# A change to a kernel

A Trainium2 kernel in raw Bass. Each change is traced through the code before it is run; then its result is given, and at the end why.

## The inputs

From the reference program:

~~~python
kernel_name = 'mk_decoder_preln_d2_seqx_r8_0bf1c4'
~~~

The reference program's inputs, by name, type and shape:

~~~text
x: float32 [2, 512, 128]
ctx_1024: float32 [2, 77, 128]
L0_attn_Wq: float32 [128, 128]
L0_attn_Wk: float32 [128, 128]
L0_attn_Wv: float32 [128, 256]
L0_attn_Wg: float32 [128, 256]
L0_attn_gk_w1: float32 [128, 16]
L0_attn_gk_w2: float32 [16, 128]
L0_attn_gk_b: float32 [128]
L0_attn_Wo: float32 [256, 128]
L0_attn_rms_w: float32 [64]
L0_xattn_in_proj_weight: float32 [384, 128]
L0_xattn_in_proj_bias: float32 [384]
L0_xattn_out_w: float32 [128, 128]
L0_xattn_out_b: float32 [128]
L0_ffn_ln1_weight: float32 [128]
L0_ffn_ln1_bias: float32 [128]
L0_ffn_ln2_weight: float32 [128]
L0_ffn_ln2_bias: float32 [128]
L0_ffn_qkv_weight: float32 [192, 128]
L0_ffn_proj_weight: float32 [128, 128]
L0_ffn_router_weight: float32 [8, 128]
L0_ffn_moe_w1: float32 [8, 128, 256]
L0_ffn_moe_w2: float32 [8, 256, 128]
L1_attn_wq: float32 [128, 1024]
L1_attn_wk: float32 [128, 1024]
L1_attn_wv: float32 [128, 1024]
L1_attn_wo: float32 [1024, 128]
L1_attn_rel_bias: float32 [32, 16]
L1_xattn_w_sim: float32 [384]
L1_xattn_b_sim: float32 [1]
L1_xattn_W_qv: float32 [512, 128]
L1_xattn_b_qv: float32 [128]
L1_ffn_W_in: float32 [128, 512]
L1_ffn_b_in: float32 [512]
L1_ffn_W_out: float32 [512, 128]
L1_ffn_b_out: float32 [128]
~~~

## The kernel

This version passes the check below. Parts that the changes do not touch are left out, as marked.

~~~python
from contextlib import ExitStack
import numpy as np
# ... lines 3 to 8 stand in the diff
P = 128
NT = 8
NG = 2
TG = 4
TOK = NT * P
S = TG * P
# ... lines 15 to 19 left out
NC = TOK // CH
CB = S // CH
XH, XD, XS = 16, 8, 77
XN = XH * XS
XBANKS = ((0, 6), (6, 11), (11, 16))
NE, FF = 8, 256
# ... lines 26 to 37 stand in the diff
def offsets(parts):
    at, out = 0, {}
    for name, width in parts:
        out[name] = at
        at += width
    return out, at
ROW, NROW = offsets([("rms", GV), ("bv", P), ("out_b", P), ("b_qv", P), ("b_out", P), ("b_sim", 1)])
WA, NWA = offsets([("q", P), ("k", P), ("gk1", LR), ("vg", 2 * DV), ("o", 2 * P)])
WB, NWB = offsets([("in", 3 * P), ("out", P), ("ctxT", NG * XS), ("qkv", 192), ("proj", P), ("router", NE), ("qv", 4 * P)])
WC, NWC = offsets([("inT", F1), ("out", F1)])
CS, NCS = offsets([("ident", P), ("bd", DV), ("causal", CH), ("head16", XH), ("before", NE * NE)])
def build(nc, x, cols, rows, wa, gk2, wb, wc, ctx_rows, cst, onehot, rel_bias, w1, w2, twq, twk, twv, two, out, stages=6):
# ... lines 50 to 57 stand in the diff
        colp = sb("colp", [P, len(COLS)])
        rowp = sb("rowp", [P, NROW])
        wA = sb("wA", [P, NWA])
# ... lines 61 to 68 left out
        ones = sb("ones", [P, P])
# ... lines 70 to 74 left out
        X = sb("X", [P, NT, P])
# ... lines 76 to 78 left out
        YT = sb("YT", [P, TOK])
# ... lines 80 to 85 left out
        VX = sb("VX", [XS, NG, XH, XD + 1])
        w1s = [sb(f"w1s{u}", [P, FF]) for u in range(2)]
        w2s = [sb(f"w2s{u}", [P, 2, P]) for u in range(2)]
# ... lines 89 to 98 stand in the diff
            H1 = gla("H1", [LR, TOK])
            U = gla("U", [P, TOK])
            LA = gla("LA", [P, TOK])
            reset = gla("reset", [P, TOK])
            G = gla("G", [P, TOK])
            GC = gla("GC", [P, TOK])
            dG = gla("dG", [P, NC])
            E0 = gla("E0", [P, TOK])
# ... lines 107 to 127 left out
        with ExitStack() as held:
            def moe(name, shape):
                return held.enter_context(nc.sbuf_tensor(name, shape, F32))
# ... lines 131 to 143 left out
            ATT = moe("ATT", [P, TOK])
# ... lines 145 to 147 left out
            gs = moe("gs", [P, NT])
            cmpg = moe("cmpg", [P, NT, NE, NE])
            cmpe = moe("cmpe", [P, NT, NE, NE])
# ... lines 151 to 166 stand in the diff
        M = sb("M", [P, NT])
        AS = sb("AS", [P, TG, XS])
        asum = sb("asum", [P, TG])
        arec = sb("arec", [P, TG])
        AST = sb("AST", [XS, S])
        HQ = sb("HQ", [P, TOK])
        HP = sb("HP", [P, TOK])
# ... lines 174 to 190 left out
        ZT = sb("ZT", [P, TOK])
        HT = sb("HT", [P, FB, TOK])
        names = """ld_x ld_a ld_b ld_c ld_bias_in st_bias dve_c act_c pool_c konst_ready
            ln_var ln_rstd ln_y ln_tp ln_yt x_done
            qk_mm h1_mm h1_ready gl_mm u_ready l_ready g_ready e_ready kp_ready qs_ready kp_tp kpt_ready vg_mm vg_ready
            a_mm am_ready kv_mm st_ready o_mm ob_ready sq_ready ss_ready sr_ready og_ready ot_mm ot_ready go_mm
# ... lines 197 to 203 stand in the diff
        block = stack.enter_context(nc.Block())
        @block.sync
        def _(sp):
            xr = x.rearrange("(t p) d -> p t d", p=P)
            for g in range(NG):
                sp.dma_start(X[:, TG * g:TG * g + TG, :], xr[:, TG * g:TG * g + TG, :]).then_inc(sm["ld_x"], 16)
            sp.dma_start(cs[:, :], cst).then_inc(sm["ld_a"], 16)
            sp.dma_start(wA[:, :], wa).then_inc(sm["ld_a"], 16)
            sp.dma_start(wG2[:, :], gk2).then_inc(sm["ld_a"], 16)
            sp.dma_start(colp[:, :], cols).then_inc(sm["ld_a"], 16)
            sp.dma_start(rowp[:, :], bass.AP(tensor=rows.tensor, offset=rows.offset, ap=[[0, P], [1, NROW]])).then_inc(sm["ld_a"], 16)
            sp.dma_start(oh[:, :], onehot).then_inc(sm["ld_bias_in"], 16)
            sp.dma_start(relb[:, :], rel_bias).then_inc(sm["ld_bias_in"], 16)
            sp.dma_start(wB[:, :], wb).then_inc(sm["ld_b"], 16)
            sp.dma_start(ctxr[:, :, :], ctx_rows.rearrange("b s d -> s b d")).then_inc(sm["ld_b"], 16)
            sp.dma_start(wC[:, :], wc).then_inc(sm["ld_c"], 16)
            sp.wait_ge(sm["bias_ready"], 1)
            sp.dma_start(bias_dram, biasr[:, :].rearrange("h (o c) -> h o c", o=1).to_broadcast([TH, P, NREL])).then_inc(sm["st_bias"], 16)
            sp.wait_ge(sm["st_bias"], 16)
            sp.wait_ge(sm["x_done"], 2)
            sp.dma_start(band[:, :, :], bass.AP(tensor=bias_dram.tensor, offset=P - 1, ap=[[NREL - 1, P], [P * NREL, TH], [1, BAND]])).then_inc(sm["ld_band"], 16)
            if stages > 2:
                def expert(e, u):
                    sp.dma_start(w1s[u][:, :], w1[bass.ds(e, 1), :, :].rearrange("e p f -> p (e f)")).then_inc(sm[f"ew{u}"], 16)
                    sp.dma_start(w2s[u][:, :, :], w2[bass.ds(e, 1), :, :].rearrange("e (c p) d -> p (e c) d", p=P)).then_inc(sm[f"ew{u}"], 16)
                for u in range(2):
                    expert(u, u)
                with sp.Fori(1, NE // 2) as i:
                    for u in range(2):
                        sp.wait_ge(sm["hid_mm"], (i * 2 + u) * 4 - 4)
                        sp.wait_ge(sm["eo_mm"], (i * 2 + u) * 2 - 2)
                        expert(i * 2 + u, u)
            if stages > 3:
                def pair_qkv(pair, u):
# ... lines 238 to 255 stand in the diff
                sp.dma_start(outr[:, TG * g:TG * g + TG, :], X[:, TG * g:TG * g + TG, :]).then_inc(sm["ld_out"], 16)
            sp.wait_ge(sm["ld_b"], 32)
            sp.wait_ge(sm["ld_c"], 16)
            sp.wait_ge(sm["ld_band"], 16)
            sp.wait_ge(sm["ld_out"], 16 * NG)
        @block.gpsimd
        def _(pool):
# ... lines 263 to 267 left out
            gp = nc.gpsimd
            gp.memset(konst[:, 0:1], EPS).then_inc(sm["konst_ready"], 1)
            gp.memset(konst[:, 1:2], 1.0).then_inc(sm["konst_ready"], 1)
            gp.memset(reset[:, :], 1.0).then_inc(sm["konst_ready"], 1)
            pool.wait_ge(sm["konst_ready"], 3)
# ... lines 273 to 280 stand in the diff
                pool.wait_ge(sm["qs_ready"], g + 1)
                for h in range(GH):
                    r = slice(GK * h, GK * h + GK)
                    link(gp.tensor_copy(QX[r, TG * g:TG * g + TG, h, :], QS[r, S * g:S * g + S].rearrange("p (t c) -> p t c", c=P)))
            pool.wait_ge(sm["ld_a"], 80)
            for g in range(NG):
# ... lines 287 to 289 left out
                gp.tensor_tensor(v, v, rms, ALU.mult).then_inc(sm["sg_ready"], 1)
            for g in range(NG):
                pool.wait_ge(sm["ob_ready"], TG * g + TG)
                t = slice(TG * g, TG * g + TG)
                gp.tensor_tensor(SQ[:, t, :], OB[:, t, :], OB[:, t, :], ALU.mult).then_inc(sm["sq_ready"], 1)
            if stages > 1:
                pool.wait_ge(sm["kb_ready"], 1)
                for b in range(NG):
                    k = KB[:, b * XS:b * XS + XS].rearrange("p (o s) -> p o s", o=1).to_broadcast([P, XH, XS])
                    m = cs[:, CS["head16"]:CS["head16"] + XH].rearrange("p (h o) -> p h o", o=1).to_broadcast([P, XH, XS])
                    gp.tensor_tensor(KX[:, b, :, :], k, m, ALU.mult).then_inc(sm["kx_ready"], 1)
                for g in range(NG):
                    t = slice(TG * g, TG * g + TG)
                    pool.wait_ge(sm["x_done"], 2 + g - 1)
                    b = row("out_b").rearrange("p (o d) -> p o d", o=1).to_broadcast([P, TG, P])
                    gp.tensor_tensor(XB[:, t, :], X[:, t, :], b, ALU.add).then_inc(sm["xb_ready"], 1)
            if stages > 2:
                for t in range(TG):
# ... lines 308 to 310 left out
                    gp.tensor_copy(a, v).then_inc(sm["at_pool"], 1)
                for g in range(NG):
                    t = slice(TG * g, TG * g + TG)
                    pool.wait_ge(sm["h2_ready"], g + 1)
                    gp.tensor_tensor(X[:, t, :], X[:, t, :], H2[:, t, :], ALU.add).then_inc(sm["xh_ready"], 1)
            if stages > 3:
                def strips(pair, u):
                    for h in range(2):
                        src = band[:, bass.ds(pair * 2 + h, 1), :].rearrange("p o c -> p (o c)")
                        side = (STRIP - BAND) // 2
                        gp.tensor_copy(strip[u][:, h, side:side + BAND], src)
                        gp.tensor_copy(strip[u][:, h, 0:side], src[:, 0:1].to_broadcast([P, side]))
                        ins = gp.tensor_copy(strip[u][:, h, side + BAND:STRIP], src[:, BAND - 1:BAND].to_broadcast([P, side]))
                    ins.then_inc(sm[f"strip{u}"], 1)
                pool.wait_ge(sm["ld_band"], 16)
                for u in range(2):
# ... lines 327 to 333 stand in the diff
                    t = slice(TG * g, TG * g + TG)
                    pool.wait_ge(sm["x_done"], 8 + g - 1)
                    b = row("b_qv").rearrange("p (o d) -> p o d", o=1).to_broadcast([P, TG, P])
                    gp.tensor_tensor(XB[:, t, :], X[:, t, :], b, ALU.add).then_inc(sm["xb_ready"], 1)
            if stages > 5:
                for g in range(NG):
                    t = slice(TG * g, TG * g + TG)
                    pool.wait_ge(sm["x_done"], 10 + g - 1)
                    b = row("b_out").rearrange("p (o d) -> p o d", o=1).to_broadcast([P, TG, P])
                    gp.tensor_tensor(XB[:, t, :], X[:, t, :], b, ALU.add).then_inc(sm["xb_ready"], 1)
        @block.scalar
        def _(act):
# ... lines 346 to 352 left out
            def rstd_of(n, g):
# ... lines 354 to 356 left out
                sc.activation(rstd[:, t], lnv[:, t], ACT.Exp, scale=-0.5).then_inc(sm["ln_rstd"], 1)
# ... lines 358 to 366 left out
            act.wait_ge(sm["konst_ready"], KONST)
            act.wait_ge(sm["ld_a"], 80)
            act.wait_ge(sm["bias_mm"], 1)
            sc.copy(biasr[:, :], bank[0][0:TH, :]).then_inc(sm["bias_ready"], 1)
# ... lines 371 to 430 left out
            for i in range(NT):
                act.wait_ge(sm["px_sub"], i + 1)
                sc.activation(PX[:, i % 2, :, :], PX[:, i % 2, :, :], ACT.Exp, scale=XD ** -0.5).then_inc(sm["px_ready"], 1)
                for j in (0, 2):
                    act.wait_ge(sm["pt_mm"], 4 * i + j + 1)
                    sc.copy(PT[:, i % 2, 4 * j:4 * j + 4, :], bank[3][0:XS, :].rearrange("p (h c) -> p h c", c=P)).then_inc(sm["pt_act"], 1)
# ... lines 437 to 447 left out
            for i in range(NT):
                act.wait_ge(sm["qkv_mm"], i + 1)
                a = P if i < TG else 0
                sc.copy(QKV[:, i, a:192], bank[i % 4][:, a:192]).then_inc(sm["qkv_ready"], 1)
            act.wait_ge(sm["sc_ready"], 1)
            sc.activation(SC[:, :, :, :], SC[:, :, :, :], ACT.Exp, scale=XD ** -0.5).then_inc(sm["se_ready"], 1)
            for g in range(NG):
                act.wait_ge(sm["att_mm"], g + 1)
                sc.copy(ATT[:, S * g:S * g + S], bank[4 + g][:, :]).then_inc(sm["att_ready"], 1)
# ... lines 457 to 461 left out
            sc.activation(lg[:, :, :], lg[:, :, :], ACT.Exp).then_inc(sm["le_ready"], 1)
            with act.Fori(0, NE // 2) as i:
                for u in range(2):
                    act.wait_ge(sm["eo_mm"], i * 4)
                    for j in range(4):
                        fb, half = j // 2, j % 2
                        act.wait_ge(sm["hid_mm"], (i * 2 + u) * 4 + j + 1)
                        sc.activation(HID[u][:, fb, S * half:S * half + S], bank[(0, 1, 3, 4)[j]][:, :],
# ... lines 470 to 472 left out
            act.preload_act_table_set("natural_log_exp_and_others")
            for g in range(NG):
# ... lines 475 to 511 stand in the diff
            sc.activation(rowj[:, :], bank[0][0:1, 0:NG * XS], ACT.Identity, bias=row("b_sim", 1, 1)).then_inc(sm["rj_ready"], 1)
            for g in range(NG):
# ... lines 514 to 516 left out
            for g in range(NG):
                act.wait_ge(sm["as_sub"], g + 1)
                sc.activation(AS[:, :, :], AS[:, :, :], ACT.Exp).then_inc(sm["as_exp"], 1)
# ... lines 520 to 522 left out
                sc.copy(AST[:, :], bank[2][0:XS, :]).then_inc(sm["ast_ready"], 1)
                act.wait_ge(sm["nm_ready"], g + 1)
                sc.activation(eb[:, TG * g:TG * g + TG], M[:, TG * g:TG * g + TG], ACT.Exp, bias=nmb[:, g:g + 1]).then_inc(sm["eb_ready"], 1)
# ... lines 526 to 530 left out
            for g in range(NG):
                for j in range(FB):
                    n = 4 * g + j
                    act.wait_ge(sm["hm_mm"], n + 1)
                    sc.activation(HT[:, j, S * g:S * g + S], bank[n % 4][:, :], ACT.Gelu, bias=col(f"bin{j}"),
                                  scale=sgel[:, j:j + 1]).then_inc(sm["ht_ready"], 1)
        @block.tensor
        def _(pe):
            mm = nc.tensor.matmul
            def tr(out_, in_, n=P):
                return nc.tensor.transpose(out_, in_, ident[0:n, 0:n])
# ... lines 542 to 552 left out
            pe.wait_ge(sm["konst_ready"], KONST)
            mm(bank[0][0:TH, :], relb[:, :], oh[:, :], start=True, stop=True).then_inc(sm["bias_mm"], 1)
# ... lines 555 to 699 left out
            for i in range(NT):
# ... lines 701 to 705 left out
                mm(bank[i % 4][:, a:192], YT[:, P * i:P * i + P], wB_("qkv", 192 - a, a), start=True, stop=True).then_inc(sm["qkv_mm"], 1)
# ... lines 707 to 727 left out
            with pe.Fori(0, NE // 2) as i:
                for u in range(2):
                    pe.wait_ge(sm[f"ew{u}"], i * 32 + 32)
                    for j in range(4):
                        fb, half = j // 2, j % 2
# ... lines 733 to 735 left out
                for u in range(2):
                    for half in range(2):
                        pe.wait_ge(sm["gel_ready"], (i * 2 + u) * 4 + 4)
                        pe.wait_ge(sm["acc_ready"], i * 4 + (half + 1 if u else 0))
                        for t in range(TG):
                            for fb in range(2):
                                ins = mm(bank[5 + half][:, P * t:P * t + P], HID[u][:, fb, S * half + P * t:S * half + P * t + P],
                                         w2s[u][:, fb, :], start=(fb == 0), stop=(fb == 1))
                        ins.then_inc(sm["eo_mm"], 1)
# ... lines 745 to 832 stand in the diff
            norm_t(6, 5, Y)
            pe.wait_ge(sm["rj_ready"], 1)
# ... lines 835 to 842 left out
            for g in range(NG):
# ... lines 844 to 849 left out
                mm(bank[3][:, 0:1], ones[0:1, :], mrow[:, g:g + 1], start=True, stop=True).then_inc(sm["mb_mm"], 1)
# ... lines 851 to 909 left out
        def _(dve):
# ... lines 911 to 931 left out
            def residual(g, src, b, stage, mult=None):
                t = slice(TG * g, TG * g + TG)
                o = bank[b][:, :].rearrange("p (t c) -> p t c", c=P)
                if mult is None:
                    ins = vv.tensor_tensor(X[:, t, :], o, src[:, t, :], ALU.add)
                else:
                    ins = vv.scalar_tensor_tensor(X[:, t, :], o, mult, src[:, t, :], ALU.mult, ALU.add)
                ins.then_inc(sm["x_done"], 1)
# ... lines 940 to 1083 left out
            vv.tensor_tensor(AT[:, TG:NT, :], AT[:, TG:NT, :], A1[:, :, :], ALU.add).then_inc(sm["at_ready"], 1)
            for g in range(NG):
                t = slice(TG * g, TG * g + TG)
                dve.wait_ge(sm["pr_mm"], g + 1)
                vv.tensor_tensor(H2[:, t, :], bank[g][:, :].rearrange("p (t c) -> p t c", c=P), Y[:, t, :], ALU.add).then_inc(sm["h2_ready"], 1)
# ... lines 1089 to 1093 left out
            vv.tensor_tensor(lg[:, :, :], r3, b1(gm[:, :]), ALU.subtract).then_inc(sm["lg_ready"], 1)
# ... lines 1095 to 1109 left out
            with dve.Fori(0, NE // 2) as i:
                for u in range(2):
                    for half in range(2):
                        dve.wait_ge(sm["eo_mm"], (i * 2 + u) * 2 + half + 1)
                        dve.wait_ge(sm["acc_ready"], i * 4 + (half + 1 if u else 0))
                        for t in range(TG):
                            n = TG * half + t
                            ins = vv.scalar_tensor_tensor(X[:, n, :], bank[5 + half][:, P * t:P * t + P],
                                                          gate[:, i * 2 + u, n:n + 1], X[:, n, :], ALU.mult, ALU.add)
                        ins.then_inc(sm["acc_ready"], 1)
            dve.wait_ge(sm["acc_ready"], 2 * NE)
            dve.sem_inc(sm["x_done"], 2)
# ... lines 1122 to 1172 stand in the diff
            for g in range(NG):
                ins = vv.tensor_scalar(RH[:, g, :], wB[:, WB["ctxT"] + XS * g:WB["ctxT"] + XS * g + XS], col("ws3"), col("ws1"), ALU.mult, ALU.add)
            ins.then_inc(sm["rh_ready"], 1)
            norm(6, X, Y, lambda g: dve.wait_ge(sm["x_done"], 6 + g + 1))
            for g in range(NG):
                dve.wait_ge(sm["bs_mm"], g + 1)
                s3 = bank[g][:, 0:TG * XS].rearrange("p (t s) -> p t s", s=XS)
                vv.tensor_reduce(M[:, TG * g:TG * g + TG], s3, AX.X, ALU.max).then_inc(sm["m_ready"], 1)
# ... lines 1181 to 1183 left out
                vv.tensor_tensor(AS[:, :, :], s3, M[:, TG * g:TG * g + TG].rearrange("p (t o) -> p t o", o=1).to_broadcast([P, TG, XS]),
                                 ALU.subtract).then_inc(sm["as_sub"], 1)
                dve.wait_ge(sm["mt_mm"], g + 1)
                vv.tensor_reduce(mrow[:, g:g + 1], bank[4 + g][0:1, :], AX.X, ALU.max).then_inc(sm["mrow_ready"], 1)
# ... lines 1188 to 1197 left out
                vv.tensor_tensor(HP[:, c], HQ[:, c], YT[:, c], ALU.mult).then_inc(sm["hq_ready"], 1)
# ... lines 1199 to 1204 left out
                vv.scalar_tensor_tensor(W0[:, g, :], wB[:, qv + 3 * P:qv + 4 * P], hb[:, g:g + 1], wB[:, qv:qv + P], ALU.mult, ALU.add).then_inc(sm["w0_ready"], 1)
# ... lines 1206 to 1227 left out
            norm(7, X, Y, lambda g: dve.wait_ge(sm["x_done"], 8 + g + 1))
# ... lines 1229 to 1237 left out
            vv.tensor_reduce(amx[:, 0:1], Y[:, :, :].rearrange("p t d -> p (t d)"), AX.X, ALU.max, apply_absolute_value=True).then_inc(sm["ax_ready"], 1)
            steps(0, 4)
            vv.tensor_scalar(sgel[:, :], inw[:, 0:FB], inx[:, 0:1], None, ALU.mult).then_inc(sm["sc_x_ready"], 1)
            for g in range(NG):
                t = slice(TG * g, TG * g + TG)
                link(vv.tensor_scalar(Z[:, t, :], Y[:, t, :], scx[:, 0:1], MAGIC, ALU.mult, ALU.add))
                vv.tensor_scalar(Z[:, t, :], Z[:, t, :], MAGIC, 32767.0, ALU.subtract, ALU.min).then_inc(sm["zq_ready"], 1)
            for g in range(NG):
                dve.wait_ge(sm["zt_mm"], g + 1)
                vv.tensor_scalar(ZT[:, S * g:S * g + S], bank[6 + g][:, :], -32768.0, None, ALU.max).then_inc(sm["zt_ready"], 1)
# ... lines 1248 to 1252 left out
            vv.tensor_reduce(amx[:, 1:2], amxs[:, 0:NG * FB], AX.X, ALU.max).then_inc(sm["ax_ready"], 1)
            steps(1, 4)
            for g in range(NG):
                h = HT[:, :, S * g:S * g + S]
                link(vv.tensor_scalar(h, h, scx[:, 1:2], MAGIC, ALU.mult, ALU.add))
                link(vv.tensor_scalar(h, h, MAGIC, 32767.0, ALU.subtract, ALU.min))
                vv.tensor_scalar(h, h, -32768.0, None, ALU.max).then_inc(sm["hq2_ready"], 1)
            for g in range(NG):
# ... lines 1261 to 1300 stand in the diff
    return (rel > 0) * 16 + np.where(d < 8, d, large)
def constants():
    p = np.arange(P)[:, None]
    before = np.arange(NE)[None, :] < np.arange(NE)[:, None]
# ... lines 1305 to 1355 left out
~~~

## The check

Each version is built for the chip and then run in the instruction-level simulator with its race detector on. The run must end, and the outputs must be finite and agree with the reference within bounds. A version can fail by a data race, a semaphore race, a deadlock, NaN or inf, wrong values, a read of memory that it has not written, or a refusal by the build. The simulator fills memory that was never written with NaN and refuses most reads of bytes that still belong to an earlier tile.

## Change 1, to the kernel above

~~~diff
--- before.py
+++ after.py
@@ -3,6 +3,7 @@
 import concourse.bass as bass
 from concourse import mybir
 F32 = mybir.dt.float32
+F16 = mybir.dt.float16
 ALU = mybir.AluOpType
 ACT = mybir.ActivationFunctionType
 AX = mybir.AxisListType
@@ -26,12 +27,18 @@
 KVH = 4
 TH, TD = 16, 64
 PAIRS = TH // 2
+ROWS = 2 * NT
+BODY = 2 * ROWS
+LAG = 3
+PROJECTIONS = [(kind, b) for kind in "qkv" for b in range(NG)]
+JOBS = len(PROJECTIONS)
+STACK = 12 * 16
 STRIP = 2 * S - P
 NREL = 4 * P
 BAND = 3 * P
 F1 = 512
 FB = F1 // P
-KONST = 9
+KONST = 8
 MAGIC = 1.5 * 2.0 ** 23
 COLS = ["gk_b", "bq", "bk", "ln1w", "ln1b", "ln2w", "ln2b", "ws1", "ws2", "ws3", "bin0", "bin1", "bin2", "bin3"]
 COL = {n: i for i, n in enumerate(COLS)}
@@ -50,8 +57,8 @@
     bias_dram = nc.dram_tensor("bias_rows", [TH, P, NREL], F32, kind="Internal").ap()
     stack = ExitStack()
     with stack:
-        def sb(name, shape):
-            return stack.enter_context(nc.sbuf_tensor(name, shape, F32))
+        def sb(name, shape, dtype=F32):
+            return stack.enter_context(nc.sbuf_tensor(name, shape, dtype))
         def sem(name):
             return stack.enter_context(nc.semaphore(name))
         bank = [stack.enter_context(nc.psum_tensor(f"bank{i}", [P, 512], F32)) for i in range(8)]
@@ -89,10 +96,9 @@
         wqs = [sb(f"wqs{u}", [P, P]) for u in range(2)]
         wks = [sb(f"wks{u}", [P, P]) for u in range(2)]
         wvs = [sb(f"wvs{u}", [P, P]) for u in range(2)]
-        wos = [sb(f"wos{u}", [P, P]) for u in range(2)]
+        wos = [sb(f"wos{u}", [P, 2, P]) for u in range(2)]
         strip = [sb(f"strip{u}", [P, 2, STRIP]) for u in range(2)]
         biasr = sb("biasr", [TH, NREL])
-        zero = sb("zero", [P, 512])
         with ExitStack() as held:
             def gla(name, shape):
                 return held.enter_context(nc.sbuf_tensor(name, shape, F32))
@@ -151,16 +157,18 @@
             rank = moe("rank", [P, NT, NE])
             gate = moe("gate", [P, NE, NT])
             HID = [moe(f"HID{u}", [P, 2, TOK]) for u in range(2)]
-        TQ = [sb(f"TQ{u}", [P, TOK]) for u in range(2)]
-        TK = [sb(f"TK{u}", [P, TOK]) for u in range(2)]
-        TV = [sb(f"TV{u}", [P, NT, P]) for u in range(2)]
+        RAWQ = [sb(f"RAWQ{n}", [P, TOK], F16) for n in ("hi", "lo")]
+        RAWK = [sb(f"RAWK{n}", [P, TOK], F16) for n in ("hi", "lo")]
+        TQ = [sb(f"TQ{u}", [P, 2, TOK], F16) for u in range(2)]
+        TK = [[sb(f"TK{n}{u}", [P, 2, TOK], F16) for n in ("hi", "lo")] for u in range(2)]
+        TV = [sb(f"TV{u}", [P, NT, 2, 2, TD], F16) for u in range(2)]
         SN = sb("SN", [P, 2, 512])
         nmx = sb("nmx", [P, 2])
         PE_ = sb("PEX", [P, 2, 512])
         psm = sb("psm", [P, 4])
         rps = sb("rps", [P, 4])
-        PTT = sb("PTT", [P, 2, 4, P])
-        CXT = sb("CXT", [P, 2, P])
+        PT1 = sb("PT1", [P, 2, 512], F16)
+        PT2 = sb("PT2", [P, 2, 512], F16)
         CTT = sb("CTT", [P, 2, P])
         RH = sb("RH", [P, NG, XS])
         rowj = sb("rowj", [1, NG * XS])
@@ -197,7 +205,8 @@
             kv_x_mm kb_ready kx_ready vx_ready qt_mm qt_ready xb_ready s_mm px_sub px_ready pt_mm pt_act pt_dve xo_mm cx_ready ct_mm ct_ready co_mm
             qkv_mm qkv_ready sc_ready se_ready at_pool at_ready att_mm att_ready pr_mm h2_ready rt_mm lg_ready le_ready gate_ready xh_ready
             ew0 ew1 hid_mm gel_ready eo_mm acc_ready moe_done
-            bias_mm bias_ready tw0 tw1 ts_mm ttr_ready exp_ready tt_mm ptt_ready tpv_mm ctx_ready tx_mm tx_ready rps_ready ld_band strip0 strip1 pair0 pair1 ts0 ts1 sg_ready
+            bias_mm bias_ready tw0 tw1 ts0 ts1 ld_band strip0 strip1 sg_ready
+            pj_mm pj_hi pj_ready stack0 stack1 ts_mm ttr_ready exp_ready rps_ready tt_mm pt1_ready pt2_ready tpv_mm ctt_ready to_mm to_ready
             rh_ready rj_mm rj_ready bs_mm m_ready as_sub as_exp as_ready ast_mm ast_ready hq_mm hq_ready mt_mm mrow_ready mb_mm nm_ready eb_ready hb_mm hb_ready w0_ready f_mm
             wq_ready wqt_mm win_ready ax_ready ax_mm am_one ab_mm sc_x_ready zq_ready zt_mm zt_ready hm_mm ht_ready hx_ready hq2_ready fo_mm ld_out""".split()
         sm = {n: sem(n) for n in names}
@@ -238,18 +247,34 @@
                     for dst, src in ((wqs, twq), (wks, twk), (wvs, twv)):
                         sp.dma_start(dst[u][:, :], src[:, bass.ds(pair * P, P)]).then_inc(sm[f"tw{u}"], 16)
                 def pair_out(pair, u):
-                    sp.dma_start(wos[u][:, :], two[bass.ds(pair * P, P), :]).then_inc(sm[f"ts{u}"], 16)
+                    for h in range(2):
+                        src = two[bass.ds(pair * P + TD * h, TD), :]
+                        for half in (slice(0, TD), slice(TD, P)):
+                            sp.dma_start(wos[u][half, h, :], src).then_inc(sm[f"ts{u}"], 16)
+                def stack_pair(done, u):
+                    sp.wait_ge(sm["pj_ready"], done + 2)
+                    for h in range(2):
+                        rows = slice(TD * h, TD * h + TD)
+                        sp.dma_start(TQ[u][0:TD, h, :], RAWQ[0][rows, :]).then_inc(sm[f"stack{u}"], 16)
+                        sp.dma_start(TQ[u][TD:P, h, :], RAWQ[1][rows, :]).then_inc(sm[f"stack{u}"], 16)
+                    sp.wait_ge(sm["pj_ready"], done + 4)
+                    for h in range(2):
+                        rows = slice(TD * h, TD * h + TD)
+                        for n in range(2):
+                            for half in (slice(0, TD), slice(TD, P)):
+                                sp.dma_start(TK[u][n][half, h, :], RAWK[n][rows, :]).then_inc(sm[f"stack{u}"], 16)
                 for u in range(2):
                     pair_qkv(u, u)
                     pair_out(u, u)
+                stack_pair(0, 0)
+                stack_pair(JOBS, 1)
                 with sp.Fori(1, PAIRS // 2) as i:
-                    sp.wait_ge(sm["tx_mm"], i * 28 - 28 + 6)
-                    pair_qkv(i * 2, 0)
-                    sp.wait_ge(sm["tx_mm"], i * 28 - 28 + 6 + Tasks(False).ready_by_16)
-                    pair_qkv(i * 2 + 1, 1)
                     for u in range(2):
-                        sp.wait_ge(sm[f"pair{u}"], i)
+                        sp.wait_ge(sm["pj_mm"], (i * 2 + u - 1) * JOBS)
+                        pair_qkv(i * 2 + u, u)
+                        sp.wait_ge(sm["to_mm"], (i * 2 + u - 1) * ROWS + 1)
                         pair_out(i * 2 + u, u)
+                        stack_pair((i * 2 + u) * JOBS, u)
             outr = out.rearrange("(t p) d -> p t d", p=P)
             for g in range(NG):
                 sp.wait_ge(sm["x_done"], 2 * (stages - 1) + g + 1)
@@ -273,8 +298,7 @@
             gp.memset(reset[:, :].rearrange("p (c s) -> p c s", s=CH)[:, :, 0:1], 0.0).then_inc(sm["konst_ready"], 1)
             for tile, value in ((QX, 0.0), (AM, 0.0)):
                 gp.memset(tile[:, :, :, :], value).then_inc(sm["konst_ready"], 1)
-            for tile, value in ((ones, 1.0), (zero, 0.0)):
-                gp.memset(tile[:, :], value).then_inc(sm["konst_ready"], 1)
+            gp.memset(ones[:, :], 1.0).then_inc(sm["konst_ready"], 1)
             gp.memset(VX[:, :, :, :], 1.0).then_inc(sm["konst_ready"], 1)
             for g in range(NG):
                 pool.wait_ge(sm["konst_ready"], KONST)
@@ -327,7 +351,7 @@
                     strips(u, u)
                 with pool.Fori(1, PAIRS // 2) as i:
                     for u in range(2):
-                        pool.wait_ge(sm[f"pair{u}"], i)
+                        pool.wait_ge(sm["ttr_ready"], (i * 2 + u - 1) * ROWS)
                         strips(i * 2 + u, u)
             if stages > 4:
                 for g in range(NG):
@@ -475,37 +499,39 @@
                 rstd_of(5, g)
             for g in range(NG):
                 take_yt(4, g)
-            t5 = T5Order()
-            def t5_task(i, body, k):
-                kind, idx, u = body[k]
-                act.wait_ge(sm["tx_mm"], i + k + 1)
-                ins = {
-                    "q": lambda: sc.copy(TQ[u][:, S * idx:S * idx + S], bank[7][:, :]),
-                    "k": lambda: sc.copy(TK[u][:, S * idx:S * idx + S], bank[7][:, :]),
-                    "v": lambda: sc.copy(TV[u][:, TG * idx:TG * idx + TG, :], bank[7][:, :].rearrange("p (t c) -> p t c", c=P)),
-                    "c": lambda: sc.copy(CTT[:, idx % 2, :], bank[7][:, 0:P]),
-                }[kind]()
-                ins.then_inc(sm["tx_ready"], 1)
-            for k in range(6):
-                t5_task(0, t5.first, k)
-            def t5_body(i, last):
-                tasks = t5.tasks(last)
-                for r in range(t5.ROWS):
-                    n = i * 32 + r
+            def high_part(i, j, u):
+                kind, b = PROJECTIONS[j]
+                act.wait_ge(sm["pj_mm"], i + j + 1)
+                src, c = bank[6 + j % 2][:, :], slice(S * b, S * b + S)
+                if kind == "v":
+                    ins = sc.copy(TV[u][:, TG * b:TG * b + TG, :, 0, :], src.rearrange("p (t h d) -> p t h d", h=2, d=TD))
+                else:
+                    ins = sc.copy((RAWQ if kind == "q" else RAWK)[0][:, c], src)
+                ins.then_inc(sm["pj_hi"], 1)
+            for j in range(JOBS):
+                high_part(0, j, 0)
+            def t5_step(i, n, s, last):
+                if s >= 1 and (s <= BODY or not last):
+                    act.wait_ge(sm["tt_mm"], n)
+                    if s >= 3:
+                        act.wait_ge(sm["tpv_mm"], n - 2)
+                    sc.copy(PT1[:, (s - 1) % 2, :], bank[2 + (s - 1) % 2][:, :]).then_inc(sm["pt1_ready"], 1)
+                if s >= 2 and (s <= BODY + 1 or not last):
+                    act.wait_ge(sm["tpv_mm"], n - 1)
+                    if s >= 3:
+                        act.wait_ge(sm["to_mm"], n - 2)
+                    sc.copy(CTT[:, s % 2, :], bank[4][:, 0:P]).then_inc(sm["ctt_ready"], 1)
+                if s < BODY or not last:
                     act.wait_ge(sm["ttr_ready"], n + 1)
-                    act.wait_ge(sm["tt_mm"], n + 1)
-                    sc.activation(PE_[:, r % 2, :], SN[:, r % 2, :], ACT.Exp, bias=nmx[:, r % 2:r % 2 + 1], scale=-1.0,
-                                  accum_out=psm[:, r % 4:r % 4 + 1]).then_inc(sm["exp_ready"], 1)
-                    for k in tasks.at(r):
-                        t5_task(i * 28 + 6, tasks.order, k)
-                    act.wait_ge(sm["tt_mm"], n + 1 + 2)
-                    act.wait_ge(sm["tpv_mm"], n + 1)
-                    sc.copy(PTT[:, r % 2, :, :], bank[2 + r % 2][:, :].rearrange("p (t c) -> p t c", c=P)).then_inc(sm["ptt_ready"], 1)
-                for k in tasks.at(t5.ROWS):
-                    t5_task(i * 28 + 6, tasks.order, k)
-            with act.Fori(0, PAIRS // 2 - 1) as i:
-                t5_body(i, False)
-            t5_body(PAIRS // 2 - 1, True)
+                    sc.activation(PE_[:, s % 2, :], SN[:, s % 2, :], ACT.Exp, bias=nmx[:, s % 2:s % 2 + 1], scale=-1.0,
+                                  accum_out=psm[:, s % 4:s % 4 + 1]).then_inc(sm["exp_ready"], 1)
+                job = t5_job(s, last)
+                if job:
+                    j, u, following = job
+                    if j == 0:
+                        act.wait_ge(sm[f"stack{1 - u}"], (i + 1) * STACK)
+                    high_part((i * 2 + 1 + following) * JOBS, j, u)
+            t5_steps(act, t5_step)
             if stages == 4:
                 return
             act.wait_ge(sm["rj_mm"], 1)
@@ -745,88 +771,67 @@
             if stages == 3:
                 return
             norm_t(5, 4, Y)
-            t5 = T5Order()
-            acc = [bank[5], bank[6]]
             pe.wait_ge(sm["ln_yt"], 10)
-            for b in range(2):
-                mm(acc[b][:, :], zero[:, 0:P], zero[:, :], start=True, stop=True, skip_group_check=True)
-            def t5_task(i, body, k, pair_i):
-                kind, idx, u = body[k]
-                pe.wait_ge(sm["tx_ready"], i + k)
-                if kind == "q" and idx == 0:
-                    pe.wait_ge(sm[f"tw{u}"], pair_i * 48 + 48)
-                if kind == "q":
-                    ins = mm(bank[7][:, :], wqs[u][:, :], YT[:, S * idx:S * idx + S], start=True, stop=True)
-                elif kind == "k":
-                    ins = mm(bank[7][:, :], wks[u][:, :], YT[:, S * idx:S * idx + S], start=True, stop=True)
-                elif kind == "v":
+            def project(base, j, u):
+                kind, b = PROJECTIONS[j]
+                o = bank[6 + j % 2]
+                if kind == "v":
                     for t in range(TG):
-                        ins = mm(bank[7][:, P * t:P * t + P], YT[:, S * idx + P * t:S * idx + P * t + P], wvs[u][:, :], start=True, stop=True)
+                        ins = mm(o[:, P * t:P * t + P], YT[:, S * b + P * t:S * b + P * t + P], wvs[u][:, :], start=True, stop=True)
                 else:
-                    ins = tr(bank[7][:, 0:P], CXT[:, idx % 2, :])
-                ins.then_inc(sm["tx_mm"], 1)
-            for k in range(6):
-                t5_task(0, t5.first, k, 0)
-            def t5_body(i, last):
-                tasks = t5.tasks(last)
-                def scores(r):
-                    u, b, qt, h = t5.where(r)
-                    n = i * 32 + r
-                    if r % 16 == 0:
-                        if r == 0:
-                            pe.wait_ge(sm["tx_ready"], i * 28 + 6)
-                        else:
-                            pe.wait_ge(sm["tx_ready"], i * 28 + 6 + tasks.ready_by_16)
-                    pe.wait_ge(sm["ttr_ready"], n - 1 if r >= 2 else n - r)
-                    mm(bank[r % 2][:, :], TQ[u][TD * h:TD * h + TD, S * b + P * qt:S * b + P * qt + P],
-                       TK[u][TD * h:TD * h + TD, S * b:S * b + S], start=True, stop=True).then_inc(sm["ts_mm"], 1)
-                def pv(r):
-                    u, b, qt, h = t5.where(r)
-                    n = i * 32 + r
-                    pe.wait_ge(sm["ptt_ready"], n + 1)
-                    pe.wait_ge(sm["ctx_ready"], n)
+                    ins = mm(o[:, :], (wqs if kind == "q" else wks)[u][:, :], YT[:, S * b:S * b + S], start=True, stop=True)
+                ins.then_inc(sm["pj_mm"], 1)
+            pe.wait_ge(sm["tw0"], 48)
+            for j in range(JOBS):
+                if j >= 2:
+                    pe.wait_ge(sm["pj_ready"], j - 1)
+                project(0, j, 0)
+            pe.sem_inc(sm["to_mm"], 1)
+            def t5_step(i, n, s, last):
+                if s < BODY or not last:
+                    u, b, qt, h = where(s)
+                    if s % ROWS == 0:
+                        pe.wait_ge(sm[f"stack{u}"], (i + s // BODY + 1) * STACK)
+                    if s >= 2:
+                        pe.wait_ge(sm["ttr_ready"], n - 1)
+                    for part in range(2):
+                        ins = mm(bank[s % 2][:, :], TQ[u][:, h, S * b + P * qt:S * b + P * qt + P],
+                                 TK[u][part][:, h, S * b:S * b + S], start=(part == 0), stop=(part == 1))
+                    ins.then_inc(sm["ts_mm"], 1)
+                if s >= 1 and (s <= BODY or not last):
+                    r = s - 1
+                    pe.wait_ge(sm["exp_ready"], n)
+                    if s >= 3:
+                        pe.wait_ge(sm["pt2_ready"], n - 2)
                     for kt in range(TG):
-                        ins = mm(bank[4][:, 0:TD], PTT[:, r % 2, kt, :], TV[u][:, TG * b + kt, TD * h:TD * h + TD],
-                                 start=(kt == 0), stop=(kt == TG - 1))
+                        ins = tr(bank[2 + r % 2][:, P * kt:P * kt + P], PE_[:, r % 2, P * kt:P * kt + P])
+                    ins.then_inc(sm["tt_mm"], 1)
+                if s >= 3:
+                    r = s - 3
+                    u, b, qt, h = where(r)
+                    pe.wait_ge(sm["ctt_ready"], n - 2)
+                    pe.wait_ge(sm["to_ready"], n - 1)
+                    if r % ROWS == 0:
+                        pe.wait_ge(sm[f"ts{u}"], (i + 1) * 64)
+                    mm(bank[5][:, 0:P], CTT[:, (s - 1) % 2, :], wos[u][:, h, :], start=True, stop=True).then_inc(sm["to_mm"], 1)
+                if s >= 2 and (s <= BODY + 1 or not last):
+                    r = s - 2
+                    u, b, qt, h = where(r)
+                    for part, (pt, ready) in enumerate(((PT1, "pt1_ready"), (PT2, "pt2_ready"))):
+                        pe.wait_ge(sm[ready], n - 1)
+                        for kt in range(TG):
+                            ins = mm(bank[4][:, 0:P], TV[u][:, TG * b + kt, h, :, :].rearrange("p n d -> p (n d)"),
+                                     pt[:, r % 2, P * kt:P * kt + P], start=(part == 0 and kt == 0), stop=(part == 1 and kt == TG - 1))
                     ins.then_inc(sm["tpv_mm"], 1)
-                def out_proj(k):
-                    u, b, qt, h = t5.where(2 * k)
-                    pe.wait_ge(sm["tx_ready"], i * 28 + 6 + tasks.of_ctx(k) + 1)
-                    if k % 8 == 0:
-                        pe.wait_ge(sm[f"ts{u}"], i * 16 + 16)
-                    ins = mm(acc[b][:, P * qt:P * qt + P], CTT[:, k % 2, :], wos[u][:, :], start=False, stop=True, skip_group_check=True)
-                    if k % 8 == 7:
-                        ins.then_inc(sm[f"pair{u}"], 1)
-                scores(0)
-                for r in range(t5.ROWS + 1):
-                    if r + 1 < t5.ROWS:
-                        scores(r + 1)
-                    for k in tasks.at(r):
-                        kind, idx, u = tasks.order[k]
-                        if kind == "c":
-                            pe.wait_ge(sm["ctx_ready"], i * 32 + 2 * idx + 2)
-                        t5_task(i * 28 + 6, tasks.order, k, i + 1 if u == 0 else i)
-                    if r < t5.ROWS:
-                        n = i * 32 + r
-                        pe.wait_ge(sm["exp_ready"], n + 1)
-                        pe.wait_ge(sm["ptt_ready"], n - 1 if r >= 2 else n - r)
-                        for kt in range(TG):
-                            ins = tr(bank[2 + r % 2][:, P * kt:P * kt + P], PE_[:, r % 2, P * kt:P * kt + P])
-                        ins.then_inc(sm["tt_mm"], 1)
-                        if r >= 1:
-                            pv(r - 1)
-                            for k in tasks.out_at(r):
-                                out_proj(k)
-                    if r == t5.ROWS - 1:
-                        pv(r)
-                for k in tasks.out_at(t5.ROWS):
-                    out_proj(k)
-            pe.wait_ge(sm["tx_ready"], 0)
-            pe.sem_inc(sm["tt_mm"], 2)
-            pe.sem_inc(sm["tpv_mm"], 2)
-            with pe.Fori(0, PAIRS // 2 - 1) as i:
-                t5_body(i, False)
-            t5_body(PAIRS // 2 - 1, True)
+                job = t5_job(s, last)
+                if job:
+                    j, u, following = job
+                    if j == 0:
+                        pe.wait_ge(sm[f"tw{u}"], (i + following + 1) * 48)
+                    base = (i * 2 + 1 + following) * JOBS
+                    pe.wait_ge(sm["pj_ready"], base + j - 1)
+                    project(base, j, u)
+            t5_steps(pe, t5_step)
             if stages == 4:
                 return
             mm(bank[0][0:1, 0:NG * XS], col("ws2"), wB_("ctxT", NG * XS), start=True, stop=True).then_inc(sm["rj_mm"], 1)
@@ -1122,51 +1127,57 @@
             if stages == 3:
                 return
             norm(5, X, Y, lambda g: dve.wait_ge(sm["x_done"], 4 + g + 1))
-            t5 = T5Order()
-            def t5_body(i, last):
-                tasks = t5.tasks(last)
-                def add_max(r):
-                    u, b, qt, h = t5.where(r)
-                    n = i * 32 + r
+            def low_part(i, j, u):
+                kind, b = PROJECTIONS[j]
+                dve.wait_ge(sm["pj_hi"], i + j + 1)
+                src, c = bank[6 + j % 2][:, :], slice(S * b, S * b + S)
+                if kind == "v":
+                    hi, lo = (TV[u][:, TG * b:TG * b + TG, :, n, :] for n in range(2))
+                    src = src.rearrange("p (t h d) -> p t h d", h=2, d=TD)
+                else:
+                    hi, lo = (tile[:, c] for tile in (RAWQ if kind == "q" else RAWK))
+                vv.tensor_tensor(lo, src, hi, ALU.subtract).then_inc(sm["pj_ready"], 1)
+            for j in range(JOBS):
+                low_part(0, j, 0)
+            dve.sem_inc(sm["to_ready"], 2)
+            def t5_step(i, n, s, last):
+                if s < BODY or not last:
+                    u, b, qt, h = where(s)
+                    if s % ROWS == 0:
+                        dve.wait_ge(sm[f"strip{u}"], i + s // BODY + 1)
                     dve.wait_ge(sm["ts_mm"], n + 1)
-                    if r % 16 == 0:
-                        dve.wait_ge(sm[f"strip{u}"], i + 1)
-                    dve.wait_ge(sm["exp_ready"], n - 1 if r >= 2 else n - r)
-                    if r >= 2:
-                        inverse(r - 2)
-                    else:
-                        vv.memset(rps[:, 2 + r:3 + r], 0.0)
+                    if s >= 2:
+                        dve.wait_ge(sm["exp_ready"], n - 1)
+                        vv.reciprocal(rps[:, (s - 2) % 4:(s - 2) % 4 + 1], psm[:, (s - 2) % 4:(s - 2) % 4 + 1]).then_inc(sm["rps_ready"], 1)
                     c = P * (TG - 1 - qt)
-                    vv.tensor_tensor_reduce(out=SN[:, r % 2, :], in0=bank[r % 2][:, :], in1=strip[u][:, h, c:c + S], scale=-1.0,
+                    vv.tensor_tensor_reduce(out=SN[:, s % 2, :], in0=bank[s % 2][:, :], in1=strip[u][:, h, c:c + S], scale=-1.0,
                                             scalar=3.0e38, op0=ALU.add, op1=ALU.min,
-                                            accum_out=nmx[:, r % 2:r % 2 + 1]).then_inc(sm["ttr_ready"], 1)
-                def inverse(r):
-                    vv.reciprocal(rps[:, r % 2:r % 2 + 1], psm[:, r % 4:r % 4 + 1]).then_inc(sm["rps_ready"], 1)
-                def context(r):
-                    u, b, qt, h = t5.where(r)
-                    n = i * 32 + r
-                    k = r // 2
-                    dve.wait_ge(sm["tpv_mm"], n + 1 + 2)
-                    dve.wait_ge(sm["rps_ready"], n + 1)
-                    if h == 0:
-                        dve.wait_ge(sm["tx_mm"], i * 28 + 6 + (tasks.of_ctx(k - 2) + 1 if k >= 2 else 0))
-                    vv.tensor_scalar(CXT[:, k % 2, TD * h:TD * h + TD], bank[4][:, 0:TD], rps[:, r % 2:r % 2 + 1], None,
-                                     ALU.mult).then_inc(sm["ctx_ready"], 1)
-                for r in range(t5.ROWS):
-                    add_max(r)
-                    if r >= 2:
-                        context(r - 2)
-                for r in (t5.ROWS - 2, t5.ROWS - 1):
-                    dve.wait_ge(sm["exp_ready"], i * 32 + r + 1)
-                    inverse(r)
-                    context(r)
-            with dve.Fori(0, PAIRS // 2 - 1) as i:
-                t5_body(i, False)
-            t5_body(PAIRS // 2 - 1, True)
-            for u in range(2):
-                dve.wait_ge(sm[f"pair{u}"], PAIRS // 2)
-            for g in range(NG):
-                residual(g, X, 5 + g, 3)
+                                            accum_out=nmx[:, s % 2:s % 2 + 1]).then_inc(sm["ttr_ready"], 1)
+                elif s <= BODY + 1:
+                    dve.wait_ge(sm["exp_ready"], n - 1)
+                    vv.reciprocal(rps[:, (s - 2) % 4:(s - 2) % 4 + 1], psm[:, (s - 2) % 4:(s - 2) % 4 + 1]).then_inc(sm["rps_ready"], 1)
+                if s >= 3:
+                    r = s - 3
+                    u, b, qt, h = where(r)
+                    dve.wait_ge(sm["to_mm"], n - 1)
+                    dve.wait_ge(sm["rps_ready"], n - 2)
+                    dve.wait_ge(sm["to_ready"], n - 1)
+                    x_tile = X[:, TG * b + qt, :]
+                    vv.scalar_tensor_tensor(x_tile, bank[5][:, 0:P], rps[:, r % 4:r % 4 + 1], x_tile,
+                                            ALU.mult, ALU.add).then_inc(sm["to_ready"], 1)
+                if s >= 1 and (s <= BODY or not last):
+                    r = s - 1
+                    dve.wait_ge(sm["pt1_ready"], n)
+                    if s >= 3:
+                        dve.wait_ge(sm["tpv_mm"], n - 2)
+                    vv.tensor_tensor(PT2[:, r % 2, :], bank[2 + r % 2][:, :], PT1[:, r % 2, :], ALU.subtract).then_inc(sm["pt2_ready"], 1)
+                job = t5_job(s, last)
+                if job:
+                    j, u, following = job
+                    low_part((i * 2 + 1 + following) * JOBS, j, u)
+            t5_steps(dve, t5_step)
+            dve.wait_ge(sm["to_ready"], TH * NT + 2)
+            dve.sem_inc(sm["x_done"], 2)
             if stages == 4:
                 return
             dve.wait_ge(sm["ld_b"], 32)
@@ -1261,40 +1272,24 @@
                 dve.wait_ge(sm["fo_mm"], g + 1)
                 dve.wait_ge(sm["xb_ready"], 4 + g + 1)
                 residual(g, XB, 6 + g, 5, inx[:, 1:2])
-class T5Order:
-    ROWS = 32
-    first = [("q", 0, 0), ("k", 0, 0), ("v", 0, 0), ("q", 1, 0), ("k", 1, 0), ("v", 1, 0)]
-    @staticmethod
-    def where(r):
-        return r // 16, r // 8 % 2, r // 2 % 4, r % 2
-    def tasks(self, last):
-        return Tasks(last)
-class Tasks:
-    def __init__(self, last):
-        self.rows = {}
-        self.order = []
-        proj = {2 * n + 1: (kind, b, 1) for n, (kind, b, _) in enumerate(T5Order.first)}
-        if not last:
-            proj |= {17 + 2 * n: (kind, b, 0) for n, (kind, b, _) in enumerate(T5Order.first)}
-        for r in range(T5Order.ROWS + 1):
-            jobs = []
-            if r in proj:
-                jobs.append(proj[r])
-            if (r % 2 == 0 and r >= 4):
-                jobs.append(("c", (r - 4) // 2, 0))
-            if r == T5Order.ROWS:
-                jobs.append(("c", 15, 0))
-            self.rows[r] = list(range(len(self.order), len(self.order) + len(jobs)))
-            self.order += jobs
-        self.ready_by_16 = 1 + max(k for k, (kind, _, u) in enumerate(self.order) if u == 1)
-    def at(self, r):
-        return self.rows[r]
-    def of_ctx(self, k):
-        return self.order.index(("c", k, 0))
-    def out_at(self, r):
-        if r == T5Order.ROWS:
-            return [14, 15]
-        return [(r - 5) // 2] if r % 2 and r >= 5 else []
+def where(r):
+    r = r % BODY
+    return r // ROWS, r // (2 * TG) % NG, r // 2 % TG, r % 2
+def t5_steps(engine, step):
+    for s in range(LAG):
+        step(0, s, s, False)
+    with engine.Fori(0, PAIRS // 2 - 1) as i:
+        for s in range(LAG, LAG + BODY):
+            step(i, i * BODY + s, s, False)
+    i = PAIRS // 2 - 1
+    for s in range(LAG, LAG + BODY):
+        step(i, i * BODY + s, s, True)
+def t5_job(s, last):
+    for u, first, following in ((1, LAG, 0), (0, LAG + ROWS, 1)):
+        j, odd = divmod(s - first, 2)
+        if 0 <= j < JOBS and not odd and not (last and following):
+            return j, u, following
+    return None
 def rel_bucket(rel):
     d = np.abs(rel)
     large = 8 + sum((d * d >= 64 * 2 ** k).astype(np.int64) for k in range(1, 8))
~~~

### Trace

**Step 1. Hunks in order.**
- F16 is added. New constants are ROWS=16, BODY=32, LAG=3, JOBS=6, STACK=192. KONST goes from 9 to 8.
- `sb` takes a dtype. `wos` becomes [P,2,P] and `zero` goes.
- T5 tiles: RAWQ/RAWK hi/lo are new. TQ, TK, TV become F16. PT1/PT2 replace PTT and CXT is gone.
- Semaphores: pj_*, stack*, pt1/pt2, ctt, to_* replace tx_*, pair*, ptt and ctx.
- SP gets `stack_pair` and new loop waits. Pool loses one memset and its strip wait changes.
- ACT, PE and DVE T5 bodies are rewritten over banks 0-1 (scores), 2-3 (transposes), 4 (PV), 5 (output), 6-7 (projections).
- T5Order is replaced by `where`, `t5_steps`, `t5_job`.

**Step 2. Counts.** The konst increments are 3, then reset 4, QX and AM 6, ones 7, VX 8, which equals KONST. `stack_pair` issues 4 TQ and 8 TK DMAs, 12*16=192=STACK. `pair_out` issues 4 DMAs, 64, matching `(i + 1) * 64`. pj_mm gains 6 per pair. Rows are 16 per pair, 128 in all, so to_ready ends at 128+2=130=`TH * NT + 2`.

**Step 3. Schedule coverage.** The prologue is s=0,1,2. Each trip is s=3..34, with s=32..34 being rows 0..2 of the next pair; n=32i+s keeps parity and mod 4. In the last trip scores stop at 31, transposes at s=32, PV at s=33, output at s=34 (row 31). Every row occurs once at each stage. `t5_job` gives u=1 jobs at s=3,5,..,13 and u=0 jobs at 19,..,29, the latter not in the last trip. That makes pairs 1..7 once each, pair 0 coming from the prologue.

**Step 4. Projections, banks 6/7.** Job base+j waits `pj_ready` ≥ base+j-1, meaning job base+j-2 is finished in the same bank. DVE reads only after `pj_hi`, so ACT and DVE never share the bank. Does the high part of the next pair overwrite RAWQ while DMAs read it? At j==0 ACT waits `stack{1-u}` ≥ (i+1)*192: for pair 1, stack0≥192; for pair 2, stack1≥192; for pair 3 (i=1), stack0≥384. DVE's low part follows pj_hi. No overlap.

**Step 5. SP reuse and deadlock.** For pair p=2i+u, SP waits pj_mm ≥ 6(p-1), so pair p-2 has finished with wqs[u]. It then waits to_mm ≥ 16(p-1)+1, where 1 is the seeded increment, so rows of pair p-2 are through wos[u] and TQ/TK[u] (scores precede output on PE, whose matmuls complete in order).
Trip by hand: stack_pair(6,1) needs pj_ready 10, met at s=9. Pair 2's weights then load, needed at s=19 as tw0≥96. to_mm≥17 comes with row 15 at s=18. Pair 2's q and k jobs run at s=19..25, before s=32 wants stack0≥384. Pair 3 weights wait pj_mm≥12, long met; to_mm≥33 comes with row 31 at s=34, and its jobs start at n=35. The last trip is the same with no u=0 jobs. Nothing waits backwards.
Could a wait on stack or tw be met by a later batch? stack0's second batch needs to_mm 17, which needs PE and ACT past their 192 waits; tw0's next batch needs the pj_mm that follows the wait. No.

**Step 6. Scores and exp.** PE writes bank s%2 after ttr_ready≥n-1, i.e. row n-2 read. DVE waits exp_ready≥n-1 before rewriting SN and nmx slots. ACT rewrites PE_ slot s%2 after tt_mm≥n in the same step, which covers row n-2. psm slot n%4 was consumed by the reciprocal of row n-4, which DVE ran before the ttr(n) that ACT awaits. The reciprocal of row n-2 awaits exp_ready≥n-1; in the tail s=32,33 cover rows 30,31.

**Step 7. Transposes and PT.** PE waits pt2_ready≥n-2 before rewriting the bank of row n-3. DVE subtracts only after pt1_ready≥n, so ACT's read of that bank is over. PT1 and PT2 slots await tpv_mm≥n-2. PV waits both pt semaphores at n-1.
Does PV see TV? At s=2 there is no direct wait on pj_ready≥6. But pt1_ready comes from ACT after all its prologue high parts, and pt2_ready from DVE after all low parts. Pair 1's v parts are at s=11,13 and first read at s=18. It holds through those counts. Overwriting TV[0] at s=27 follows PV of row 15 at s=17, via pj_mm.

**Step 8. PV and output.** PV at s writes bank 4 after the same step's ctt_ready≥n-2 wait (row n-3 copied). ACT writes CTT[s%2] after to_mm≥n-2, row n-4 with the seed. PE reads CTT[(s-1)%2], the slot where row s-3 was put at step s-1. Bank 5 is rewritten after to_ready≥n-1: at n=3 this is 2, the seed. DVE reads after to_mm≥n-1, rps_ready≥n-2 and its own previous to_ready, which also covers X for h=0 then h=1.

**Step 9. Wait cycle inside a step.** PE(s) needs exp of row n-1, ctt of row n-3, to_ready of row n-4, pt of row n-2, all produced at step s-1. ACT(s) needs tt and tpv from PE(s), then ttr(n). DVE(s) needs scores(n), output(n-3) from PE(s), then pt1(n-1) from ACT(s), issued before ACT's wait for ttr(n). Job waits come last on all three. No cycle.

**Step 10. Arithmetic.** TQ holds qhi over qlo; TK[n] repeats k part n in both halves, so two matmuls sum (qhi+qlo)(khi+klo). TV columns (n d) give vhi and vlo contexts on 128 partitions, and wos repeats its 64 rows, so the product adds them. PT1+PT2 rebuild P. Scaling by rps per query partition is right as output rows are queries. Residues of order 2^-22 are far below ordinary tolerance.

**Step 11. Operand legality and layout.** Matmul operands are F16 with F16, or fp32 with fp32 (CTT, wos, PE_ with ident). PSUM writes are fp32 matmuls only. Each DVE op has at most one PSUM tensor input. The v views are [P,4,2,64], with t and h mergeable. DMAs keep dtype; starts at partition 64 are fine.

**Step 12. Neighbours.** Strip reuse waits ttr_ready≥16(p-1), DVE waits strip{u} at i+1 or i+2. `x_done` gets +2 after to_ready≥130, giving 8, as norm 6 and Pool expect. X is rewritten from s=3, after norm 5 has produced YT (ln_yt≥10 gates PE). Bank 0 and 1 users later on PE follow exp of row 31; banks 2-4 are released through pt2 and ctt.

**Step 13. Space.** Change per partition: -2048 +1024 +8192 (TK) +8192 (RAW) -5120 +4096 = +14336. The T5 tiles come after the `held` scopes and reuse their space, so they count against the larger of these. The full sum lies in omitted lines and cannot be formed. Unseen uses of `zero` likewise.

**Step 14. Weighing.** No fault emerges. The riskiest new access is stacking DMAs reading RAWQ/RAWK beside the next pair's high parts, closed by `act.wait_ge(sm[f"stack{1 - u}"], (i + 1) * STACK)`. The leftover risk is SBUF space. The forecast is a pass.

Verdict before the run: it passes the check (chance of passing: 83 in 100).

### Result

The version passed the check.

## Why change 1 passed

A near version failed with a data race:

~~~text
PsumBankConflict: PSUM bank conflict (core 0): PE WRITE(bank5) and the earlier DVE READ(bank5) both use PSUM bank 5, partitions 0-31, and nothing orders them: the earlier instruction is DVE instruction #417 and engine PE is only synchronized with DVE instructions through #416.
[cut]
~~~

From that version to this one:

~~~diff
--- before.py
+++ after.py
@@ -521,5 +521,5 @@
                     if s >= 3:
                         act.wait_ge(sm["to_mm"], n - 2)
-                    sc.copy(CTT[:, s % 2, :], bank[4][:, P * (s % 2):P * (s % 2) + P]).then_inc(sm["ctt_ready"], 1)
+                    sc.copy(CTT[:, s % 2, :], bank[4][:, 0:P]).then_inc(sm["ctt_ready"], 1)
                 if s < BODY or not last:
                     act.wait_ge(sm["ttr_ready"], n + 1)
@@ -811,8 +811,8 @@
                     u, b, qt, h = where(r)
                     pe.wait_ge(sm["ctt_ready"], n - 2)
-                    pe.wait_ge(sm["to_ready"], n - 2)
+                    pe.wait_ge(sm["to_ready"], n - 1)
                     if r % ROWS == 0:
                         pe.wait_ge(sm[f"ts{u}"], (i + 1) * 64)
-                    mm(bank[5][:, P * (r % 2):P * (r % 2) + P], CTT[:, (s - 1) % 2, :], wos[u][:, h, :], start=True, stop=True).then_inc(sm["to_mm"], 1)
+                    mm(bank[5][:, 0:P], CTT[:, (s - 1) % 2, :], wos[u][:, h, :], start=True, stop=True).then_inc(sm["to_mm"], 1)
                 if s >= 2 and (s <= BODY + 1 or not last):
                     r = s - 2
@@ -821,5 +821,5 @@
                         pe.wait_ge(sm[ready], n - 1)
                         for kt in range(TG):
-                            ins = mm(bank[4][:, P * (s % 2):P * (s % 2) + P], TV[u][:, TG * b + kt, h, :, :].rearrange("p n d -> p (n d)"),
+                            ins = mm(bank[4][:, 0:P], TV[u][:, TG * b + kt, h, :, :].rearrange("p n d -> p (n d)"),
                                      pt[:, r % 2, P * kt:P * kt + P], start=(part == 0 and kt == 0), stop=(part == 1 and kt == TG - 1))
                     ins.then_inc(sm["tpv_mm"], 1)
@@ -1164,5 +1164,5 @@
                     dve.wait_ge(sm["to_ready"], n - 1)
                     x_tile = X[:, TG * b + qt, :]
-                    vv.scalar_tensor_tensor(x_tile, bank[5][:, P * (r % 2):P * (r % 2) + P], rps[:, r % 4:r % 4 + 1], x_tile,
+                    vv.scalar_tensor_tensor(x_tile, bank[5][:, 0:P], rps[:, r % 4:r % 4 + 1], x_tile,
                                             ALU.mult, ALU.add).then_inc(sm["to_ready"], 1)
                 if s >= 1 and (s <= BODY or not last):
~~~

The place that the near version broke is bank 5. In each step PE writes one output row there and DVE reads it back, a single row deep.

At step n PE writes row n-3. DVE seeds `to_ready` with 2, so the value is k+3 once row k has been read. `pe.wait_ge(sm["to_ready"], n - 1)` therefore means that row n-4, the row just before, has left the bank. At n=3 the seed alone meets it.

The near version waited for `n - 2`, which proves only row n-5. It put alternate rows in different blocks of 128 columns, `P * (r % 2)`, so the bytes did not overlap but the bank did. Its message reports exactly this: a PE write and a DVE read of bank 5, partitions 0-31, with PE synchronized one DVE instruction short, "#416" against #417. Instruction #417 is likely the `scalar_tensor_tensor` that reads bank 5.

The rule comes from the message and from the Trainium skill's PSUM page: guard by bank and quadrant, not by address; disjoint columns still collide.

Bank 4 has the same shape. `pe.wait_ge(sm["ctt_ready"], n - 2)` stands before the PV matmuls and proves that row n-3 was copied out before row n-2 is written. This wait is the same in both versions.

The trace in hindsight. The forecast was right. Step 8 decided it: "Bank 5 is rewritten after to_ready≥n-1: at n=3 this is 2, the seed." With the seed, n-1 is reached when row n-4 has been read, as recounted. Step 14 ranked the RAWQ/RAWK stacking as riskiest; the near run shows bank 5 as the tighter place, already closed in step 8. The space sum of 14336 bytes recounts correctly; step 13 could not form the total because of left-out lines, and step 10 judged the fp16 residues by estimate against an unseen tolerance. The pass settles both for the check. No run on a chip was made.

To carry over. When a pipelined loop hands a PSUM bank from one engine to another, convert each wait into the row it proves, seeds included, and require the last reader of the whole bank to be done, even where the columns alternate.
